# A change to a kernel

A Trainium2 kernel in Tile. Each change is traced through the code before it is run; then its result is given, and at the end why.

## The inputs

From the reference program:

~~~python
kernel_name = 'mk_conv_seq_d2_conv_nchw512_da11cf'
def setup_inputs(seed: int = 0):
    np.random.seed(seed)
    _w = jnp.asarray
    def _rec_inputs():
        import jax
        import jax.numpy as jnp
        _gk = jax.random.key(seed)
        x = -0.0002928 + 1 * jax.random.normal(jax.random.fold_in(_gk, 1), (8, 512, 32, 32), jnp.float32)
        return x
    x = _rec_inputs()
    def _L0_conv_setup():
        import jax, jax.numpy as jnp
        import numpy as np
        import math
        C = 512
        NUM_HEADS = 8
        HEAD_DIM = C // NUM_HEADS
        GROUPS = 8
        EPS = 1e-05
        key = jax.random.key(seed)
        ks = jax.random.split(key, 7)
        B, H, W = (8, 32, 32)
        x = jax.random.normal(ks[0], (B, C, H, W), dtype=jnp.float32)
        gn_scale = jax.random.normal(ks[1], (C,), dtype=jnp.float32) * 0.02 + 1.0
        gn_bias = jax.random.normal(ks[2], (C,), dtype=jnp.float32) * 0.02
        qkv_w = jax.random.normal(ks[3], (3 * C, C), dtype=jnp.float32) / math.sqrt(C)
        qkv_b = jax.random.normal(ks[4], (3 * C,), dtype=jnp.float32) * 0.02
        proj_w = jax.random.normal(ks[5], (C, C), dtype=jnp.float32) / math.sqrt(C)
        proj_b = jax.random.normal(ks[6], (C,), dtype=jnp.float32) * 0.02
        return {'x': x, 'gn_scale': gn_scale, 'gn_bias': gn_bias, 'qkv_w': qkv_w, 'qkv_b': qkv_b, 'proj_w': proj_w, 'proj_b': proj_b}
    _L0_conv_all = _L0_conv_setup()
    _L0_conv_in = {k: v for k, v in _L0_conv_all.items() if k in ('gn_scale', 'gn_bias', 'qkv_w', 'qkv_b', 'proj_w', 'proj_b', )}
    del _L0_conv_all
    def _L1_conv_setup():
        import jax, jax.numpy as jnp
        import numpy as np
        NUM_HEADS = 8
        NUM_GROUPS = 32
        EPS = 1e-05
        key = jax.random.key(seed)
        ks = jax.random.split(key, 7)
        B, C, H, W = (8, 512, 32, 32)
        x = jax.random.normal(ks[0], (B, C, H, W), dtype=jnp.float32)
        gn_w = jnp.ones((C,), dtype=jnp.float32)
        gn_b = jnp.zeros((C,), dtype=jnp.float32)
        qkv_w = jax.random.normal(ks[1], (3 * C, C), dtype=jnp.float32) * (1.0 / np.sqrt(C))
        qkv_b = jnp.zeros((3 * C,), dtype=jnp.float32)
        proj_w = jax.random.normal(ks[2], (C, C), dtype=jnp.float32) * (1.0 / np.sqrt(C))
        proj_b = jnp.zeros((C,), dtype=jnp.float32)
        return {'x': x, 'gn_w': gn_w, 'gn_b': gn_b, 'qkv_w': qkv_w, 'qkv_b': qkv_b, 'proj_w': proj_w, 'proj_b': proj_b}
    _L1_conv_all = _L1_conv_setup()
    _L1_conv_in = {k: v for k, v in _L1_conv_all.items() if k in ('gn_w', 'gn_b', 'qkv_w', 'qkv_b', 'proj_w', 'proj_b', )}
    del _L1_conv_all
    return {
        "x": x,
        "L0_conv_gn_scale": _L0_conv_in["gn_scale"],
        "L0_conv_gn_bias": _L0_conv_in["gn_bias"],
        "L0_conv_qkv_w": _L0_conv_in["qkv_w"],
        "L0_conv_qkv_b": _L0_conv_in["qkv_b"],
        "L0_conv_proj_w": _L0_conv_in["proj_w"],
        "L0_conv_proj_b": _L0_conv_in["proj_b"],
        "L1_conv_gn_w": _L1_conv_in["gn_w"],
        "L1_conv_gn_b": _L1_conv_in["gn_b"],
        "L1_conv_qkv_w": _L1_conv_in["qkv_w"],
        "L1_conv_qkv_b": _L1_conv_in["qkv_b"],
        "L1_conv_proj_w": _L1_conv_in["proj_w"],
        "L1_conv_proj_b": _L1_conv_in["proj_b"],
    }
~~~

## The kernel

This version passes the check below. Parts that the changes do not touch are left out, as marked.

~~~python
import math
from collections import deque
from contextlib import ExitStack
from functools import partial
import concourse.bass as bass
import concourse.tile as tile
from concourse import mybir
from concourse.bass import ts
from concourse.masks import make_identity
F32 = mybir.dt.float32
I32 = mybir.dt.int32
AF = mybir.ActivationFunctionType
ALU = mybir.AluOpType
AX = mybir.AxisListType
DEP = mybir.DependencyInfo(mybir.DependencyClass.Sync, mybir.DependencyReason.DATA)
P = 128
HEADS = 8
EPS = 1e-5
GROUPS = (8, 32)
GAMMA, BETA, QB, KB, VB, PB = range(6)
SUM_MIN, SUM_MAX = 2.0**-20, 2.0**60
def name_of(i):
    return getattr(i, "ins", i).name
def fast_path(ctx, tc, x, qkv_wT, proj_wT, vecs, groups, out, flag):
    nc = tc.nc
    B, C, N = x.shape
    CC = C // P
    D = C // HEADS
    NT = N // P
    FD = 512
    NH = N // FD
    H = P // 2
    FD2 = FD // 2
    BL = 32
    SCALE = 1.0 / math.sqrt(D)
    INNER = {"q": (2, 5, 4, 3), "k": (1, 2, 7, 5, 4, 3), "o": (2, 3, 4)}
    assert D == H and C == FD
    def pool(name, bufs, **kw):
        return ctx.enter_context(tc.tile_pool(name=name, bufs=bufs, **kw))
    const = pool("const", 1)
    wpool = pool("wpool", 1)
# ... lines 42 to 45 left out
    ppool = pool("ppool", 4)
    accpool = pool("accpool", 2)
    tpool = pool("tpool", 1)
    tmppool = pool("tmppool", 1)
    trpool = pool("trpool", 2)
# ... lines 51 to 55 left out
    sbank = [ps.tile([P, 2, FD], F32, tag=f"s{i}", name=f"s{i}") for i in range(2)]
    apair = [ps.tile([P, 2, FD], F32, tag=f"a{i}", name=f"a{i}") for i in range(2)]
    abank = [apair[i // 2][:, i % 2, :] for i in range(4)]
    turns = [t[:, i, :] for i in range(2) for t in (*sbank, *apair)]
    vec = const.tile([P, 2, 6, CC], F32, name="vec")
    gmat = const.tile([P, 2, P], F32, name="gmat")
    ones = const.tile([P, H], F32, name="ones")
    half = const.tile([P, CC], F32, name="half")
    okay = const.tile([P, 2 * BL], F32, name="okay")
    asum = const.tile([P, 2 * B * CC], F32, name="asum")
    inner_left = [
        {
            sel: mids.tile([P, len(ks), 3, P], F32, tag=f"il{sel}{l}", name=f"il{sel}{l}")
# ... lines 69 to 72 left out
    mid = [mids.tile([C, N], F32, tag=f"mid{b}", name=f"mid{b}") for b in range(B)]
    units = [(l, b) for l in range(2) for b in range(B)]
    def gate(*insts):
        n = nc.tensor.nop(nofuse=True)
        n = getattr(n, "ins", n)
        for i in insts:
            tc.add_manual_dep(n, name_of(i), DEP, reason="tiles of the PE run independently")
    def load_x(u, tiles, first=0):
        l, b = units[u]
        src = x[b] if l == 0 else mid[b]
        for c, t in enumerate(tiles, first):
            nc.sync.dma_start(t, src[c * P : (c + 1) * P, :])
    def load_xn(u):
        t = xnpool.tile([P, CC, N], F32, tag="xn", name=f"xn_{u}")
        load_x(u, [t[:, c, :] for c in range(CC)])
        return t
    def load_res(u):
        tiles = [ppool.tile([P, N], F32, tag="p", name=f"x_{u}_{c}") for c in range(CC)]
        load_x(u, tiles)
        return tiles
    def load_weights(l, which=range(3), after=None):
        mats = []
        src = qkv_wT[l].rearrange("(c p) o -> p c o", p=P)
        for i in which:
            a = wpool.tile([P, CC, C], F32, tag=f"w{i}", name=f"w{i}_{l}")
            n = nc.sync.dma_start(a, src[:, :, i * C : (i + 1) * C])
            if after is not None:
                tc.add_manual_dep(
                    getattr(n, "ins", n), name_of(after), DEP, reason="x comes first"
                )
                after = None
            mats.append(a)
        return mats
    def mix_weights(l, mats, engine, first=0):
        lefts, parts = [], []
        add, sub = engine.tensor_add, engine.tensor_sub
        for i, a in enumerate(mats, first):
            a11, a12 = a[:, :2, :FD2], a[:, 2:, :FD2]
            a21, a22 = a[:, :2, FD2:], a[:, 2:, FD2:]
            s1, s2, s4 = (
                wpool.tile([P, 2, FD2], F32, tag=f"s{k}w{i}", name=f"s{k}w{i}_{l}")
                for k in (1, 2, 4)
            )
            parts += [
                partial(add, s1, a21, a22), partial(sub, s2, s1, a11),
                partial(sub, a21, a11, a21), partial(sub, s4, a12, s2),
            ]
            lefts.append({1: a11, 2: a12, 3: s4, 4: a22, 5: s1, 6: s2, 7: a21})
        return lefts, parts
    def mix_right(name, low, high):
        b11, b12 = low[:, :, :FD], low[:, :, FD:]
        b21, b22 = high[:, :, :FD], high[:, :, FD:]
        factors = {1: b11, 2: b21, 3: b22, 7: b12}
        def part(i):
            if i == 0:
                for k, n in ((5, 1), (6, 2), (4, 4)):
                    factors[k] = tpool.tile([P, 2, FD], F32, tag=f"{name[0]}{n}", name=f"{name}_t{n}")
            t1, t2, t4 = (factors[k] for k in (5, 6, 4))
            nc.vector.tensor_sub(
                *((t1, b12, b11), (t2, b22, t1), (t4, b21, t2), (b12, b22, b12))[i]
            )
        return factors, [partial(part, i) for i in range(4)]
    def mix_inner(b, t, engine):
        b11, b12 = b[:, 0, :FD2], b[:, 0, FD2:]
        b21, b22 = b[:, 1, :FD2], b[:, 1, FD2:]
        t1, t2, t3, t4 = (t[:, i, :] for i in range(4))
        sub = engine.tensor_sub
        return {1: b11, 2: b21, 3: b22, 4: t4, 5: t1, 6: t2, 7: t3}, [
            partial(sub, t1, b12, b11), partial(sub, t2, b22, t1),
            partial(sub, t3, b22, b12), partial(sub, t4, b21, t2),
        ]
    def inner_lefts(k, left, made):
        a11, a12 = left[:, 0, :P], left[:, 1, :P]
        a21, a22 = left[:, 0, P:], left[:, 1, P:]
        s1, s2, s4 = made
        return {1: a11, 2: a12, 3: s4, 4: a22, 5: s1, 6: s2, 7: a21}
    def mix_inner_in(b, t, engine):
        sub = engine.tensor_sub
        b11, b12 = b[:, 0, :FD2], b[:, 0, FD2:]
        b21, b22 = b[:, 1, :FD2], b[:, 1, FD2:]
        t1, t2, t4 = (t[:, i, :] for i in range(3))
        sub(t1, b12, b11)
        sub(t2, b22, t1)
        sub(b12, b22, b12)
        sub(t4, b21, t2)
        return {1: b11, 2: b21, 3: b22, 4: t4, 5: t1, 6: t2, 7: b12}
    def mix_inner_left(l, lefts):
        sub = nc.gpsimd.tensor_sub
        def part(sel, n, k, room, after=None):
            left = lefts[sel][k]
            s1, s2, s4 = (room[:, j * P : (j + 1) * P] for j in range(3))
            a11, a12 = left[:, 0, :P], left[:, 1, :P]
            a21, a22 = left[:, 0, P:], left[:, 1, P:]
            first = nc.gpsimd.tensor_add(s1, a21, a22)
            first = getattr(first, "ins", first)
            if after is not None:
                tc.add_manual_dep(first, name_of(after), DEP, reason="spread over attention")
            sub(s2, s1, a11)
            sub(a21, a11, a21)
            sub(s4, a12, s2)
            nc.sync.dma_start(inner_left[l][sel][:, n], room.rearrange("p (s o) -> p s o", s=3))
        return [partial(part, sel, n, k) for sel in lefts for n, k in enumerate(INNER[sel])]
    def left_rooms(name, pool, tag, cols):
        t = pool.tile([P, cols], F32, tag=tag, name=name)
        return [t[:, i : i + 3 * P] for i in range(0, cols - 3 * P + 1, 3 * P)]
    def load_inner_left(u):
        l, _ = units[u]
        flat = vpool.tile([P, NT, C], F32, tag="v", name=f"il_{u}").rearrange("p t o -> p (t o)")
        made, end = {}, 0
        for sel in "qk":
            ks = INNER[sel]
            first, end = end, end + len(ks) * 3 * P
            part = flat[:, first:end].rearrange("p (k s o) -> p k s o", s=3, o=P)
            nc.sync.dma_start(part, inner_left[l][sel])
            made[sel] = {k: [part[:, j, i, :] for i in range(3)] for j, k in enumerate(ks)}
        return made
    def load_proj(l, tag):
        w = wpool.tile([P, CC, C], F32, tag=tag, name=f"wproj_{l}_{tag}")
        nc.sync.dma_start(w, proj_wT[l].rearrange("(c p) o -> p c o", p=P))
        return w
    def norm_parts(u, xs, lo=0, hi=CC):
        l, _ = units[u]
        st = {}
        n = hi - lo
        def work(name):
            return small.tile([P, CC], F32, tag=name, name=f"{name}_{u}_{lo}")[:, :n]
        def stats(c, h):
            if c == lo and h == 0:
                st["stats"] = small.tile([P, CC, NH, 6], F32, tag="stats", name=f"stats_{u}_{lo}")
                st["mv"] = small.tile([P, CC, 2], F32, tag="mv", name=f"mv_{u}_{lo}")[:, :n, :]
            st["last"] = nc.vector.bn_stats(st["stats"][:, c - lo, h, :], xs[:, c, ts(h, FD)])
        def aggregate():
            for c in range(n):
                st["last"] = nc.vector.bn_aggr(
                    st["mv"][:, c, :], st["stats"][:, c, :, :].rearrange("p h s -> p (h s)")
                )
        def grouped(bank, rhs, *after):
            gate(*after)
            for r in range(2):
                rows = slice(r * H, (r + 1) * H)
                nc.tensor.matmul(
                    bank[rows, :n], gmat[rows, l, rows], rhs[rows], start=True, stop=True
                )
        def means(bank, *after):
            grouped(bank, st["mv"][:, :, 0], st["last"], *after)
            mean = st["mean"] = work("mean")
            nc.vector.tensor_copy(mean, bank[:, :n])
            d = work("d")
            nc.vector.tensor_sub(d, st["mv"][:, :, 0], mean)
            d2 = work("d2")
            nc.vector.tensor_mul(d2, d, d)
            e = st["e"] = work("e")
            st["last"] = nc.vector.tensor_add(e, d2, st["mv"][:, :, 1])
        def variances(bank, *after):
            grouped(bank, st["e"], st["last"], *after)
            var = st["var"] = work("var")
            st["last"] = nc.vector.tensor_scalar_add(var, bank[:, :n], EPS)
            y = st["y"] = work("y")
            nc.gpsimd.tensor_tensor(y, var, half[:, :n], ALU.pow)
# ... lines 232 to 247 left out
        def apply(c, h):
            cols = xs[:, c, ts(h, FD)]
            nc.scalar.activation(
                cols, cols, AF.Identity,
                bias=st["shift"][:, c - lo : c - lo + 1], scale=st["scale"][:, c - lo : c - lo + 1],
            )
        def apply_now(c, h):
            cols = xs[:, c, ts(h, FD)]
            nc.vector.tensor_scalar(
                cols, cols, st["scale"][:, c - lo : c - lo + 1], st["shift"][:, c - lo : c - lo + 1],
                ALU.mult, ALU.add,
            )
        return st, stats, aggregate, means, variances, scales, apply, apply_now
    def norm_first(xs, weights, mixing):
        bank = sbank[1][:, 0, :]
        (
            (first, stats_1, aggregate_1, means_1, variances_1, scales_1, apply_1, apply_now_1),
            (second, stats_2, aggregate_2, means_2, variances_2, scales_2, apply_2, apply_now_2),
        ) = (norm_parts(0, xs, lo, lo + 2) for lo in (0, 2))
        def idle_products(n, of=gmat.rearrange("p l m -> p (l m)")):
            for _ in range(n):
                nc.tensor.matmul(
                    sbank[0][:, 0, : 2 * P], of[:, :P], of[:, : 2 * P], start=True, stop=True
                )
        idle_products(3, xs[:, 0, :])
        for h in range(NH):
            stats_1(0, h)
        mixing_w = weights(first["last"])
        for h in range(NH):
            stats_1(1, h)
        aggregate_1()
        stats_2(2, 0)
        means_1(bank)
        idle_products(3)
        stats_2(2, 1)
        variances_1(bank)
        idle_products(4)
        for h in range(NH):
            stats_2(3, h)
        aggregate_2()
        scales_1()
        apply_now_1(0, 0)
        apply_1(1, 0)
        apply_now_1(0, 1)
        apply_1(1, 1)
        means_2(bank, first["last"])
        idle_products(3)
        mixing_w[0]()
        def rest():
            variances_2(bank)
            mixing[0]()
            scales_2()
            for h in (1, 0):
                apply_now_2(2, h)
                apply_2(3, h)
            mixing[1]()
            mixing_w[1]()
        return rest, mixing_w
# ... lines 306 to 322 left out
    def blocks(name, left, right, tokens, c11, others, done, u3_in, summed, inner={}, rests=None,
               u2_in=(trpool, "tr"), between=None, behind=None, p1=None):
        bx, by, bz = apair[0], sbank[0], apair[1]
        sums, taken = [], []
        def products(bank, k, start, stop, between=None):
            block_product(bank, left[k], right[k], tokens, start, stop, between)
        def inner_products(bank, k, first=False):
# ... lines 330 to 340 left out
            }
            def step(j):
                nc.tensor.matmul(
                    dst[j], a[j], b[j], start=j in (1, 5) or first and j in (2, 4),
                    stop=j not in (1, 6), skip_group_check=True,
                )
                if j in to:
                    taken.append(nc.scalar.copy(to[j], dst[j]))
# ... lines 349 to 351 left out
        def fold(rest):
            add = nc.gpsimd.tensor_add
            add(rest[:, 0, FD2:], rest[:, 0, FD2:], rest[:, 1, FD2:])
            add(rest[:, 1, FD2:], rest[:, 1, :FD2], rest[:, 1, FD2:])
        def add_rest(r, h, rest, alone=None):
            if rest is not None:
                fold(rest)
                rests(r, h, rest, alone)
        def work(pool, tag, k):
            sums.append(pool.tile([P, 2, FD], F32, tag=tag, name=f"{k}_{name}"))
            return sums[-1]
# ... lines 363 to 388 left out
        rest = inner_products(bx, 2, fresh)
# ... lines 390 to 404 left out
        rest = inner_products(by, 4)
# ... lines 406 to 410 left out
        rest = inner_products(bz, 3)
# ... lines 412 to 417 left out
    def plain_sum(_, to, bank, more):
        nc.vector.tensor_add(to, bank, more)
    ORDER, ORDER_5, ORDER_1 = (1, 2, 3, 6, 5, 4, 7), (1, 5, 2, 6, 3, 4, 7), (2, 3, 1, 4, 5, 6, 7)
    def room_of(pool, tag):
        return lambda name: pool.tile([P, 2, FD], F32, tag=tag, name=name)
    def inner_of(w, sel, left):
        x, z, s1 = apair[0], apair[1], sbank[1]
# ... lines 425 to 439 left out
    def projections(w, rest, between=None):
        u = w.u
        l, _ = units[u]
        w.last = {"q": [], "k": [], "v": []}
        g = 0
        def done(_):
            nonlocal g
            g += 1
            for part in rest.get(g, ()):
                part()
        early = {"q": {}, "k": {}, "v": {}}
        if between is not None:
            copies = []
            def behind():
                for i, sel, bank, pool, tag in (
                    (1, "k", apair[1], ppool, "p"), (2, "v", sbank[1], rbpool, "rb")
                ):
                    block_product(bank, w.lefts[i][1], w.right[1], sel == "v", True, True)
                    p1 = pool.tile([P, 2, FD], F32, tag=tag, name=f"p1_{sel}_{u}")
                    copies.append(partial(nc.scalar.copy, p1, bank))
                    early[sel]["p1"] = p1
# ... lines 461 to 484 left out
            def summed(r, to, bank, more):
                for i in range(2):
                    pr = 2 * r + i
                    nc.vector.scalar_tensor_tensor(
                        to[:, i, :], bank[:, i, :], vec[:, l, bias, pr : pr + 1], more[:, i, :],
                        ALU.add, ALU.add,
                    )
            def others(r, h, bank, more, part=None):
                for i in range(2):
                    pr = 2 * r + i
                    n = FD if part is None or i == 0 else FD2
                    to, one, two = tiles[pr][:, h * FD : h * FD + n], bank[:, i, :n], more[:, i, :n]
                    w.last[sel].append(
                        nc.vector.tensor_add(to, one, two) if h else
                        nc.vector.scalar_tensor_tensor(
                            to, one, vec[:, l, bias, pr : pr + 1], two, ALU.add, ALU.add
                        )
                    )
            def rests(r, h, rest, alone=None):
                add = nc.gpsimd.tensor_add
                for i in range(2):
                    cols = tiles[2 * r + i][:, ts(h, FD)]
                    if alone is not None and i == 1:
                        add(cols[:, FD2:], alone[:, 1, FD2:], rest[:, 1, FD2:])
                        w.last[sel].append(add(cols[:, :FD2], cols[:, :FD2], rest[:, 1, :FD2]))
                    else:
                        w.last[sel].append(add(cols, cols, rest[:, i, :]))
# ... lines 512 to 518 left out
        def values():
            w.v = vpool.tile([P, NT, C], F32, tag="v", name=f"v_{u}")
            def of_tokens(t):
                return t.rearrange("p a (b o) -> p (a b) o", b=2)
            def v11(bank, more, _):
                to, cols = w.v[:, : NT // 2, :FD2], of_tokens(bank)
                w.last["v"].append(
                    nc.scalar.copy(to, cols) if more is None else
                    nc.vector.tensor_add(to, cols, of_tokens(more))
                )
            def v_others(r, h, bank, more, _=None):
                w.last["v"].append(
                    nc.vector.tensor_add(
                        w.v[:, ts(h, NT // 2), ts(r, FD2)], of_tokens(bank), of_tokens(more)
                    )
                )
# ... lines 535 to 544 left out
        if not w.v_first:
            values()
    def project(w, after):
        l, b = units[w.u]
        dst = mid[b] if l == 0 else out[b]
        g = 0
        def plus(to, o, cols, more):
            return nc.vector.scalar_tensor_tensor(
                to, cols, vec[:, l, PB, o : o + 1], more, ALU.add, ALU.add
            )
        def done(sums):
            nonlocal g
            g += 1
            for i in range(2):
                if g == 2:
                    u2 = sums[1][:, i, :]
                    plus(u2, i, w.res[i][:, FD:], u2)
                elif g == 4:
                    u3 = sums[2][:, i, :]
                    plus(u3, 2 + i, w.res[2 + i][:, FD:], u3)
                elif g == 5:
                    p1 = sums[0][:, i, :]
                    plus(p1, 2 + i, w.res[2 + i][:, :FD], p1)
            after(g)
        results = {}
        def store(o, h):
            nc.sync.dma_start(dst[o * P : (o + 1) * P, ts(h, FD)], results[o, h])
        def c11(bank, *_):
            for i in range(2):
                cols = results[i, 0] = w.res[i][:, :FD]
                plus(cols, i, bank[:, i, :], cols)
        def others(r, h, bank, more, _=None):
            for i in range(2):
                o = 2 * r + i
                results[o, h] = more[:, i, :]
                w.evac[h] = nc.vector.tensor_add(more[:, i, :], bank[:, i, :], more[:, i, :])
                if (r, h) == (1, 1):
                    store(o, h)
        def rests(r, h, rest, _):
            for i in range(2):
                o = 2 * r + i
                cols = results[o, h]
                nc.gpsimd.tensor_add(cols, cols, rest[:, i, :])
                store(o, h)
        w.evac = [None, None]
        x, z, s1 = apair[0], apair[1], sbank[1]
        tmp = room_of(tmppool, "tmp")
        plan = {
            2: (s1, z, ORDER, tmp), 4: (x, s1, ORDER, tmp), 3: (s1, x, ORDER, room_of(accpool, "acc"))
        }
        inner = {k: (*w.inner_o[k], *plan[k]) for k in w.inner_o}
        w.taken = blocks(
            f"o_{w.u}", w.left, w.right_o, False, c11, others, done, (rbpool, "rb"), plain_sum, inner, rests
        )
# ... lines 599 to 601 left out
        def products(g, c):
            o, h = divmod(g, NH)
            nc.tensor.matmul(
                turns[g], w.wproj[:, c, ts(o, P)], w.ao[c // 2][:, c % 2, ts(h, FD)],
                start=(c == 0), stop=(c == CC - 1),
            )
# ... lines 608 to 610 left out
        for part in rest:
# ... lines 612 to 620 left out
    def attention(w, at_step, at_end):
        u = w.u
        w.ao = [
            aopool.tile([P, 2, N], F32, tag=f"ao{i}", name=f"ao_{u}_{i}") for i in range(2)
# ... lines 625 to 627 left out
        state = {"exp": [], "p": [], "free": [[], []], "acc": {}}
        tmps = tmppool.tile([P, 2, FD], F32, tag="tmp", name=f"tmp_{u}")
        def scores(s):
# ... lines 631 to 659 left out
            p = ppool.tile([P, 2, FD], F32, tag="p", name=f"p_{u}_{s}")
# ... lines 661 to 686 left out
        def summed(s, p):
            c, t = divmod(s, NT)
            if t == 0:
                state["first"] = p
                return
            acc = state["acc"].get(c)
            if t == 1:
                acc = accpool.tile([P, 2, FD], F32, tag="acc", name=f"acc_{u}_{c}")
                state["acc"][c] = acc
                nc.vector.tensor_add(acc, state["first"], p)
            else:
                nc.vector.tensor_add(acc, acc, p)
        def evacuate(c):
            pr, qh = divmod(c, NH)
            banks = abank[2 * (c % 2) : 2 * (c % 2) + 2]
            tmp = tmps[:, c % 2, :]
            i0 = nc.scalar.copy(tmp, banks[0])
            i1 = nc.vector.tensor_add(w.ao[pr // 2][:, pr % 2, ts(qh, FD)], banks[1], tmp)
            state["free"][c % 2] = [i0, i1]
        def transposed(c):
            tr = trpool.tile([P, 2, FD], F32, tag="tr", name=f"tr_{u}_{c}")
            nc.vector.transpose(tr, state["acc"].pop(c))
            state["tr"] = tr
        def reduced(c):
            pr, qh = divmod(c, NH)
            if qh == 0:
                state["red"] = small.tile([P, 2, NH, FD // BL], F32, tag="red", name=f"red_{u}_{pr}")
# ... lines 714 to 717 left out
            if qh == NH - 1:
                lt = small.tile([BL, P // BL - 1, 2 * BL], F32, tag="lt", name=f"lt_{u}_{pr}")
# ... lines 720 to 724 left out
        def reciprocals(pr):
            def work(name):
                return small.tile([BL, 2 * BL], F32, tag=name, name=f"{name}_{u}_{pr}", bufs=1)
# ... lines 728 to 739 left out
            drec = dram.tile([2, N], F32, tag="drec", name=f"drec_{u}_{pr}")
# ... lines 741 to 743 left out
            rb = rbpool.tile([P, N], F32, tag="rb", name=f"rb_{u}_{pr}")
# ... lines 745 to 749 left out
        def divide(pr):
            col = u * CC + pr
            nc.vector.scalar_tensor_tensor(
                w.ao[pr // 2][:, pr % 2, :], w.ao[pr // 2][:, pr % 2, :], 1.0, state["rb"], ALU.mult, ALU.mult,
                accum_out=asum[:, col : col + 1],
            )
        def add_bias(pr, h):
            cols = w.ao[pr // 2][:, pr % 2, ts(h, FD)]
            nc.scalar.activation(
                cols, cols, AF.Identity, bias=vec[:, units[u][0], VB, pr : pr + 1]
            )
        follow = {s: [s - 1] for s in range(NT, n_steps)}
        follow.update({s: [s - 2] for s in range(2, NT - 1)})
        follow[NT - 1] = [NT - 3, NT - 2]
        follow[n_steps - 2] = []
        follow[n_steps - 1] = [n_steps - 3, n_steps - 2]
        for s in range(n_steps):
            c, t = divmod(s, NT)
            p = scores(s)
            for done in follow.get(s, ()):
                products(done)
            if t == 0 and c > 0:
                evacuate(c - 1)
                transposed(c - 1)
            if t == 2 and c > 0:
                reduced(c - 1)
            if c % NH == 1 and t == 0 and c > 1:
                reciprocals(c // NH - 1)
            if c % NH == 1 and t == 6 and c > 1:
                divide(c // NH - 1)
            if c % NH == 0 and t in (2, 3) and c > 2:
                add_bias(c // NH - 2, t - 2)
            summed(s, p)
            at_step(s, state)
        products(n_steps - 1)
        at_end()
# ... lines 786 to 790 left out
        def bias_last():
            for h in range(NH):
                add_bias(CC - 1, h)
        w.right_o, mixing = mix_right(f"o_{u}", *w.ao)
        parts = {
            3: [lambda: reciprocals(CC - 1)], 10: [lambda: divide(CC - 1)], 14: [bias_last],
            17: mixing[:2], 21: [mixing[3], mixing[2]],
        }
        w.inner_o = {}
        l, _ = units[u]
        src = inner_left[l]["o"].rearrange("p k s o -> p (k s) o")
        lefts = []
        def load_left():
            n = 2 * FD // P
            t = trpool.tile([P, n, P], F32, tag="tr", name=f"lo_{u}")
            nc.sync.dma_start(t, src[:, :n, :])
            lefts.extend(t[:, i, :] for i in range(n))
        def mix_o(k):
            tag = {2: "x2", 3: "x1", 4: "x4"}[k]
            room = tpool.tile([P, 4, FD2], F32, tag=tag, name=f"ro{k}_{u}")
            if k == INNER["o"][-1]:
                w.inner_o[k] = mix_inner_in(w.right_o[k], room, nc.vector)
                lefts.append(room[:, 3, :P])
                nc.sync.dma_start(lefts[-1], src[:, len(lefts) - 1, :])
            else:
                w.inner_o[k], subs = mix_inner(w.right_o[k], room, nc.vector)
                for part in subs:
                    part()
        def finish():
            for i, k in enumerate(INNER["o"]):
                w.inner_o[k] = (inner_lefts(k, w.left[k], lefts[3 * i : 3 * i + 3]), w.inner_o[k])
        parts[15] = [load_left]
        parts[18] = [partial(mix_o, 2)]
        parts[21] += [partial(mix_o, 4), partial(mix_o, 3)]
        w.finish = finish
        return parts
    xn = xnpool.tile([P, CC, N], F32, tag="xn", name="xn_0")
    tiles = [xn[:, c, :] for c in range(CC)]
    load_x(0, tiles[:2])
    nc.sync.dma_start(gmat, groups.rearrange("l p m -> p l m"))
    load_x(0, tiles[2:], 2)
    nc.sync.dma_start(vec, vecs.rearrange("p (l v c) -> p l v c", l=2, v=6))
    nc.vector.memset(ones, 1.0)
    nc.vector.memset(half, -0.5)
    nc.vector.memset(okay, 1.0)
    right, mixing = mix_right("x_0", xn[:, :2], xn[:, 2:])
    lefts, left_o, mixing_o = [], {}, []
    def first_weights(after):
        made, parts = mix_weights(0, load_weights(0, after=after), nc.vector)
        lefts.extend(made)
        (made,), parts_o = mix_weights(0, [load_proj(0, "wproj")], nc.vector, 3)
        left_o.update(made)
        mixing_o.extend(parts_o)
        return parts
    between, mixing_w = norm_first(xn, first_weights, mixing)
    rest = {g: mixing_w[i : i + 2] for i, g in ((2, 1), (8, 3), (10, 5), (4, 8), (6, 10))}
    rest[12] = mixing_o
    old = None
    for u in range(2 * B):
        w = Unit()
        w.u, w.right, w.lefts, w.inner = u, right, lefts, None
        w.evac_before, w.taken_before = [], []
        rest.setdefault(2, []).extend([mixing[3], mixing[2]])
        for sel in "qk":
            tiles = [
                qkpool.tile([P, N], F32, tag=sel, name=f"{sel}_{u}_{pr}") for pr in range(CC)
            ]
            setattr(w, sel, tiles)
        if u > 0:
            w.made, w.inner, parts = old.made_next, {}, {}
            for k in INNER["q"]:
                room = ppool.tile([P, 4, FD2], F32, tag="p", name=f"r{k}_{u}")
                w.inner[k], parts[k] = mix_inner(right[k], room, nc.gpsimd)
            for k, pr in ((1, 3), (7, 2)):
                room = w.k[pr].rearrange("p (a b) -> p a b", a=4)
                w.inner[k], parts[k] = mix_inner(right[k], room, nc.vector)
            for part in parts[2] + parts[5]:
                part()
            for g, k in ((2, 4), (3, 3), (5, 1), (7, 7)):
                rest.setdefault(g, []).extend(parts[k])
        if u == B - 1:
            coming, made_parts = [], []
            def mix_coming(lo, hi):
                for part in coming[1][lo:hi]:
                    part()
            def first_made():
                made_parts.extend(mix_inner_left(1, dict(zip("qk", coming[0]))))
                for room in left_rooms("lt", trpool, "tr", 2 * FD):
                    made_parts.pop(0)(room)
            rest[14].append(lambda: coming.extend(mix_weights(1, load_weights(1, (0, 1)), nc.vector)))
            for g, lo, hi in ((15, 0, 4), (17, 4, 6), (20, 6, 8)):
                rest.setdefault(g, []).append(partial(mix_coming, lo, hi))
            rest[20].append(first_made)
        if u == 0:
            def first_left_part(i, part):
                part(left_rooms(f"l{i}", tpool, ("o1", "o2", "o4")[i % 3], 2 * FD)[0])
            after = [14] * len(INNER["q"]) + [
                14 + {1: 1, 2: 3, 7: 4, 5: 5, 4: 6, 3: 7}[k] for k in INNER["k"]
            ]
            for i, part in enumerate(mix_inner_left(0, dict(zip("qk", lefts)))):
                rest.setdefault(after[i], []).append(partial(first_left_part, i, part))
        projections(w, rest, between)
        between = None
        if old is not None:
            old.res = load_res(old.u)
        nxt = None
        if u + 1 < 2 * B:
            xn = load_xn(u + 1)
            nxt = norm_parts(u + 1, xn)
            right, mixing = mix_right(f"x_{u + 1}", xn[:, :2], xn[:, 2:])
        else:
            again = load_xn(u)
            w.res = [again[:, c, :] for c in range(CC)]
            w.wproj = load_proj(1, "w0")
        left_parts = []
        if u == B - 1:
            lefts = coming[0]
            rooms = left_rooms("lw2", wpool, "w2", CC * C)
            for k in (1, 2, 4):
                rooms += left_rooms(f"ls{k}", wpool, f"s{k}w2", 2 * FD2)
            made_parts = [
                partial(part, rooms[i % len(rooms)]) for i, part in enumerate(made_parts)
            ]
        def stats_of(*which):
            for i in which if nxt is not None else ():
                nxt[1](i // NH, i % NH)
        if old is not None:
            old.left = left_o
            old.finish()
            stats_after = {3: (0, 1, 2), 4: (3,), 6: (4, 5), 7: (6, 7)}
            def after(g):
                stats_of(*stats_after.get(g, ()))
                if u == B - 1:
                    for part in {3: made_parts[:3], 7: made_parts[3:]}.get(g, ()):
                        part()
            project(old, after)
            if u == B - 1:
                left_v, mixing_w = mix_weights(1, load_weights(1, (2,)), nc.vector, 2)
                lefts = lefts + left_v
                left_parts = [
                    lambda _, i=i: [part() for part in mixing_w[i : i + 2]] for i in (0, 2)
                ]
            w.evac_before, w.taken_before = old.evac, old.taken
            if u == B:
                (left_o,), mixing_o = mix_weights(1, [load_proj(1, "wproj")], nc.vector, 3)
                left_parts = [
                    lambda _, i=i: [part() for part in mixing_o[i : i + 2]] for i in (0, 2)
                ]
        if u % B == 0:
            left_parts = left_parts + [
                lambda step, i=i, part=part: part(
                    left_rooms(f"lo{i}_{u}", tpool, f"o{i}", 2 * FD)[0], step
                )
                for i, part in zip(
                    (1, 2, 4), mix_inner_left(units[u][0], {"o": left_o})
                )
            ]
        def at_step(s, state):
            if nxt is None:
                return
            st, stats, aggregate, means, variances, scales, apply, _ = nxt
            c, t = divmod(s, NT)
            if left_parts and t in (3, 7) and s >= 3 * NT - 1:
                left_parts.pop(0)(state["exp"][-1])
            pair = (c + 1) % 2
            free = state["free"][pair]
            late = int(u == 0)
            if late and NT // 2 <= s < 2 * NT and s % 3 != 2:
                stats_of((s - NT // 2) * 2 // 3)
            if c == 1 + late and t == 1:
                aggregate()
            elif c == 1 + late and t == 3:
                means(abank[2 * pair], *free)
                free[:] = [st["last"]]
            elif c == 1 + late and t == 5:
                variances(abank[2 * pair], *free)
                free[:] = [st["last"]]
            elif c == 2 + late and t == 0:
                scales()
            elif late and 3 <= c < 6 and t in (3, 5, 7):
                i = 3 * (c - 3) + (t - 3) // 2
                if i < CC * NH:
                    apply(i // NH, i % NH)
            elif not late and 2 <= c < 2 + CC and t in (4, 6):
                apply(c - 2, int(t == 6))
            elif c == 2 + CC and t in (2, 5):
                mixing[int(t == 5)]()
        def at_end():
            if u + 1 < 2 * B:
                w.made_next = load_inner_left(u + 1)
        rest = attention(w, at_step, at_end)
        old = w
    both = const.tile([P, 1], F32, name="both")
    def verdict():
        fin = small.tile([P, 2 * B * CC], F32, tag="fin", name="fin", bufs=1)
        nc.vector.tensor_scalar(fin, asum, 0.0, 0.0, ALU.mult, ALU.is_equal)
        low = small.tile([P, 2], F32, tag="low", name="low", bufs=1)
        nc.vector.tensor_reduce(low[:, 0:1], fin, AX.X, ALU.min)
        nc.vector.tensor_reduce(low[:, 1:2], okay, AX.X, ALU.min)
        nc.vector.tensor_mul(both, low[:, 0:1], low[:, 1:2])
    project_last(old, [part for g in (3, 10, 14) for part in rest[g]] + [verdict])
    nc.tensor.matmul(turns[0][:1, :1], both, ones[:, :1], start=True, stop=True)
    nc.scalar.copy(flag, turns[0][:1, :1])
def general_path(ctx, tc, x, qkv_wT, proj_wT, vecs, groups, out):
    nc = tc.nc
    B, C, N = x.shape
    CC = C // P
    D = C // HEADS
    NT = N // P
    FD = 512
    NH = N // FD
    QC = 256
    KT = FD // P
    SCALE = 1.0 / math.sqrt(D)
    def pool(name, bufs, **kw):
        return ctx.enter_context(tc.tile_pool(name="g" + name, bufs=bufs, **kw))
# ... lines 1007 to 1012 left out
    ppool = pool("ppool", 2)
# ... lines 1014 to 1017 left out
    def bank(name):
        return ps_1.tile([P, FD], F32, tag="bank", name="g" + name)
    vec = const.tile([P, 2, 6, CC], F32, name="gvec")
    nc.sync.dma_start(vec, vecs.rearrange("p (l v c) -> p l v c", l=2, v=6))
    gmat = const.tile([P, 2, P], F32, name="ggmat")
    nc.sync.dma_start(gmat, groups.rearrange("l p m -> p l m"))
    wqkv, wproj = [], []
    for l in range(2):
        w = const.tile([P, CC, 3 * C], F32, name=f"gwqkv_{l}")
        nc.sync.dma_start(w, qkv_wT[l].rearrange("(c p) o -> p c o", p=P))
        wqkv.append(w)
        w = const.tile([P, CC, C], F32, name=f"gwproj_{l}")
        nc.sync.dma_start(w, proj_wT[l].rearrange("(c p) o -> p c o", p=P))
        wproj.append(w)
    ident = const.tile([P, P], F32, name="gident")
    make_identity(nc, ident)
    def group_norm(l, xs):
        def work(name, *shape):
            return small.tile([P, *(shape or (CC,))], F32, tag=name, name=f"g{name}_{l}")
# ... lines 1037 to 1060 left out
        s1 = work("s1")
        nc.vector.tensor_mul(s1, var, r0)
        s2 = work("s2")
# ... lines 1064 to 1075 left out
        for c in range(CC):
            t = xnpool.tile([P, N], F32, tag="xn", name=f"gxn_{l}_{c}")
# ... lines 1078 to 1082 left out
    def layer(l, b, xs):
        xn = group_norm(l, xs)
        vT = []
        for t in range(NT):
# ... lines 1087 to 1092 left out
            v = vpool.tile([P, C], F32, tag="v", name=f"gv_{l}_{t}")
# ... lines 1094 to 1096 left out
        for pr in range(CC):
            q = qkpool.tile([P, N], F32, tag="q", name=f"gq_{l}_{pr}")
            k = qkpool.tile([P, N], F32, tag="k", name=f"gk_{l}_{pr}")
            ao = aopool.tile([P, N], F32, tag="ao", name=f"gao_{l}_{pr}")
# ... lines 1101 to 1119 left out
            for chunk in range(N // QC):
                pav = bank(f"pav_{l}_{pr}_{chunk}")
                for j in range(2):
                    rows = slice(j * D, (j + 1) * D)
                    pts = ptpool.tile([P, NT, QC], F32, tag="pts", name=f"gpts_{l}_{pr}_{chunk}_{j}")
                    for col in range(QC // P):
                        i = chunk * (QC // P) + col
                        name = f"{l}_{pr}_{i}_{j}"
                        s = ps_s.tile([P, N], F32, tag="s", name=f"gs_{name}")
# ... lines 1129 to 1133 left out
                        nmax = small.tile([P, 1], F32, tag="nmax", name=f"gnmax_{name}")
                        nc.vector.tensor_reduce(nmax, s, AX.X, ALU.max, negate=True)
                        p = ppool.tile([P, N], F32, tag="p", name=f"gp_{name}")
                        sums = small.tile([P, 1], F32, tag="sums", name=f"gsums_{name}")
                        nc.scalar.activation(p, s, AF.Exp, bias=nmax, accum_out=sums)
                        rsum = small.tile([P, 1], F32, tag="rsum", name=f"grsum_{name}")
# ... lines 1140 to 1170 left out
    with tc.For_i(0, B, 1) as b:
        xs = []
        for c in range(CC):
            t = xpool.tile([P, N], F32, tag="x", name=f"gx_{c}")
# ... lines 1175 to 1182 left out
def attention_blocks_kernel(tc, x, qkv_wT, proj_wT, vecs, groups, out):
    nc = tc.nc
    with tc.tile_pool(name="flag", bufs=1) as keep:
        flag = keep.tile([1, 1], I32, name="flag")
        with ExitStack() as ctx:
            ctx.enter_context(tc.manual_schedule())
            fast_path(ctx, tc, x, qkv_wT, proj_wT, vecs, groups, out, flag)
        good = nc.values_load(flag[0:1, 0:1], min_val=0, max_val=P)
        with tc.If(good < P, preferred_fallthrough_block=False):
            with ExitStack() as ctx:
                general_path(ctx, tc, x, qkv_wT, proj_wT, vecs, groups, out)
def kernel(**inputs):
# ... lines 1195 to 1198 left out
    B, C, H, W = given["x"].shape
# ... lines 1200 to 1222 left out
    aps = {
        name: nc.dram_tensor(name, a.shape, mybir.dt.from_np(a.dtype), kind="ExternalInput").ap()
        for name, a in arrays.items()
    }
    out = nc.dram_tensor("out_dram", (B, C, H * W), F32, kind="ExternalOutput").ap()
# ... lines 1228 to 1240 left out
~~~

## The check

Each version is built for the chip and then run in the instruction-level simulator with its race detector on. The run must end, and the outputs must be finite and agree with the reference within bounds. A version can fail by a data race, a semaphore race, a deadlock, NaN or inf, wrong values, a read of memory that it has not written, or a refusal by the build. The simulator fills memory that was never written with NaN and refuses most reads of bytes that still belong to an earlier tile. Tile gives a tile its slot at its first write; tiles of one tag take their slots in the order in which the code first writes them, while other ready work may be reordered; a deadlock over slots is found when the kernel is built.

## Change 1, to the kernel above

~~~diff
--- before.py
+++ after.py
@@ -158,9 +158,9 @@
         return {1: b11, 2: b21, 3: b22, 4: t4, 5: t1, 6: t2, 7: b12}
     def mix_inner_left(l, lefts):
         sub = nc.gpsimd.tensor_sub
-        def part(sel, n, k, room, after=None):
+        def part(sel, n, k, room, after=None, later=None):
             left = lefts[sel][k]
-            s1, s2, s4 = (room[:, j * P : (j + 1) * P] for j in range(3))
+            s1, s2, s4 = room
             a11, a12 = left[:, 0, :P], left[:, 1, :P]
             a21, a22 = left[:, 0, P:], left[:, 1, P:]
             first = nc.gpsimd.tensor_add(s1, a21, a22)
@@ -170,11 +170,18 @@
             sub(s2, s1, a11)
             sub(a21, a11, a21)
             sub(s4, a12, s2)
-            nc.sync.dma_start(inner_left[l][sel][:, n], room.rearrange("p (s o) -> p s o", s=3))
+            def out():
+                for j in range(3):
+                    nc.sync.dma_start(inner_left[l][sel][:, n, j, :], room[j])
+            if later is None:
+                out()
+            else:
+                later.append(out)
         return [partial(part, sel, n, k) for sel in lefts for n, k in enumerate(INNER[sel])]
     def left_rooms(name, pool, tag, cols):
         t = pool.tile([P, cols], F32, tag=tag, name=name)
-        return [t[:, i : i + 3 * P] for i in range(0, cols - 3 * P + 1, 3 * P)]
+        slices = [t[:, i : i + P] for i in range(0, cols, P)]
+        return [slices[i : i + 3] for i in range(0, len(slices) - 2, 3)]
     def load_inner_left(u):
         l, _ = units[u]
         flat = vpool.tile([P, NT, C], F32, tag="v", name=f"il_{u}").rearrange("p t o -> p (t o)")
@@ -803,15 +810,23 @@
         def load_left():
             n = 2 * FD // P
             t = trpool.tile([P, n, P], F32, tag="tr", name=f"lo_{u}")
-            nc.sync.dma_start(t, src[:, :n, :])
             lefts.extend(t[:, i, :] for i in range(n))
+            if u == B:
+                w.making = mix_inner_left(l, {"o": left_o})
+            else:
+                nc.sync.dma_start(t, src[:, :n, :])
+        def make_left(i):
+            w.making[i](lefts[3 * i : 3 * i + 3], later=behind_loads)
         def mix_o(k):
             tag = {2: "x2", 3: "x1", 4: "x4"}[k]
             room = tpool.tile([P, 4, FD2], F32, tag=tag, name=f"ro{k}_{u}")
             if k == INNER["o"][-1]:
                 w.inner_o[k] = mix_inner_in(w.right_o[k], room, nc.vector)
                 lefts.append(room[:, 3, :P])
-                nc.sync.dma_start(lefts[-1], src[:, len(lefts) - 1, :])
+                if u == B:
+                    make_left(2)
+                else:
+                    nc.sync.dma_start(lefts[-1], src[:, len(lefts) - 1, :])
             else:
                 w.inner_o[k], subs = mix_inner(w.right_o[k], room, nc.vector)
                 for part in subs:
@@ -820,6 +835,8 @@
             for i, k in enumerate(INNER["o"]):
                 w.inner_o[k] = (inner_lefts(k, w.left[k], lefts[3 * i : 3 * i + 3]), w.inner_o[k])
         parts[15] = [load_left]
+        if u == B:
+            parts[20] = [partial(make_left, 0), partial(make_left, 1)]
         parts[18] = [partial(mix_o, 2)]
         parts[21] += [partial(mix_o, 4), partial(mix_o, 3)]
         w.finish = finish
@@ -845,7 +862,7 @@
     between, mixing_w = norm_first(xn, first_weights, mixing)
     rest = {g: mixing_w[i : i + 2] for i, g in ((2, 1), (8, 3), (10, 5), (4, 8), (6, 10))}
     rest[12] = mixing_o
-    old = None
+    old, behind_loads = None, []
     for u in range(2 * B):
         w = Unit()
         w.u, w.right, w.lefts, w.inner = u, right, lefts, None
@@ -868,24 +885,27 @@
                 part()
             for g, k in ((2, 4), (3, 3), (5, 1), (7, 7)):
                 rest.setdefault(g, []).extend(parts[k])
+        if u == B + 1:
+            for g, part in zip((9, 10, 12, 13), mixing_o):
+                rest.setdefault(g, []).append(part)
         if u == B - 1:
-            coming, made_parts = [], []
+            coming = []
             def mix_coming(lo, hi):
                 for part in coming[1][lo:hi]:
                     part()
-            def first_made():
-                made_parts.extend(mix_inner_left(1, dict(zip("qk", coming[0]))))
-                for room in left_rooms("lt", trpool, "tr", 2 * FD):
-                    made_parts.pop(0)(room)
             rest[14].append(lambda: coming.extend(mix_weights(1, load_weights(1, (0, 1)), nc.vector)))
             for g, lo, hi in ((15, 0, 4), (17, 4, 6), (20, 6, 8)):
                 rest.setdefault(g, []).append(partial(mix_coming, lo, hi))
-            rest[20].append(first_made)
         if u == 0:
             def first_left_part(i, part):
-                part(left_rooms(f"l{i}", tpool, ("o1", "o2", "o4")[i % 3], 2 * FD)[0])
+                tag = ("o1", "o2", "o4")[i % 3]
+                part(left_rooms(f"l{i}", tpool, tag, 2 * FD)[0])
             after = [14] * len(INNER["q"]) + [
                 14 + {1: 1, 2: 3, 7: 4, 5: 5, 4: 6, 3: 7}[k] for k in INNER["k"]
+            ]
+            rest[13] = [
+                partial(first_left_part, i, part)
+                for i, part in enumerate(mix_inner_left(0, {"o": left_o}))
             ]
             for i, part in enumerate(mix_inner_left(0, dict(zip("qk", lefts)))):
                 rest.setdefault(after[i], []).append(partial(first_left_part, i, part))
@@ -898,18 +918,22 @@
             xn = load_xn(u + 1)
             nxt = norm_parts(u + 1, xn)
             right, mixing = mix_right(f"x_{u + 1}", xn[:, :2], xn[:, 2:])
+            for transfer in behind_loads:
+                transfer()
+            behind_loads.clear()
         else:
             again = load_xn(u)
             w.res = [again[:, c, :] for c in range(CC)]
             w.wproj = load_proj(1, "w0")
-        left_parts = []
+        left_parts = {}
         if u == B - 1:
             lefts = coming[0]
             rooms = left_rooms("lw2", wpool, "w2", CC * C)
             for k in (1, 2, 4):
                 rooms += left_rooms(f"ls{k}", wpool, f"s{k}w2", 2 * FD2)
             made_parts = [
-                partial(part, rooms[i % len(rooms)]) for i, part in enumerate(made_parts)
+                partial(part, rooms[i % len(rooms)])
+                for i, part in enumerate(mix_inner_left(1, dict(zip("qk", lefts))))
             ]
         def stats_of(*which):
             for i in which if nxt is not None else ():
@@ -921,37 +945,25 @@
             def after(g):
                 stats_of(*stats_after.get(g, ()))
                 if u == B - 1:
-                    for part in {3: made_parts[:3], 7: made_parts[3:]}.get(g, ()):
+                    for part in made_parts[:3] if g == 3 else ():
                         part()
             project(old, after)
             if u == B - 1:
                 left_v, mixing_w = mix_weights(1, load_weights(1, (2,)), nc.vector, 2)
                 lefts = lefts + left_v
-                left_parts = [
-                    lambda _, i=i: [part() for part in mixing_w[i : i + 2]] for i in (0, 2)
-                ]
+                left_parts = {(c, NT - 1): part for c, part in enumerate(made_parts[3:])}
+                for c, i in ((2, 0), (4, 2)):
+                    left_parts[c, 3] = lambda _, i=i: [part() for part in mixing_w[i : i + 2]]
             w.evac_before, w.taken_before = old.evac, old.taken
             if u == B:
                 (left_o,), mixing_o = mix_weights(1, [load_proj(1, "wproj")], nc.vector, 3)
-                left_parts = [
-                    lambda _, i=i: [part() for part in mixing_o[i : i + 2]] for i in (0, 2)
-                ]
-        if u % B == 0:
-            left_parts = left_parts + [
-                lambda step, i=i, part=part: part(
-                    left_rooms(f"lo{i}_{u}", tpool, f"o{i}", 2 * FD)[0], step
-                )
-                for i, part in zip(
-                    (1, 2, 4), mix_inner_left(units[u][0], {"o": left_o})
-                )
-            ]
         def at_step(s, state):
             if nxt is None:
                 return
             st, stats, aggregate, means, variances, scales, apply, _ = nxt
             c, t = divmod(s, NT)
-            if left_parts and t in (3, 7) and s >= 3 * NT - 1:
-                left_parts.pop(0)(state["exp"][-1])
+            if (c, t) in left_parts:
+                left_parts[c, t](state["exp"][-1])
             pair = (c + 1) % 2
             free = state["free"][pair]
             late = int(u == 0)
~~~

### Trace

1. Hunks in order.
- `mix_inner_left`: `room` becomes a list of three [P, P] slices. Three DMAs to `inner_left[l][sel][:, n, j, :]` replace one, or go to `later`.
- `left_rooms`: returns groups of three slices.
- `load_left`, `make_left`, `mix_o`, `parts[20]`: for `u == B`, the "o" factors are made in place in tag `tr` (trpool, 2 slots) and in `room[:, 3, :P]`.
- `behind_loads`: a list that is drained after `load_xn` and `mix_right`.
- `u == B + 1`: the four `mixing_o` parts go to groups 9, 10, 12, 13.
- `u == B - 1` before projections: `first_made` is removed, with its two `tr` rooms.
- `u == 0`: the "o" parts go to `rest[13]`, in tpool tags o1, o2, o4.
- `u == B - 1` after projections: ten `made_parts` over `rooms` from tags w2, s1w2, s2w2, s4w2. Three run in `after(3)`, seven in `left_parts` at `(c, NT - 1)`, and `mixing_w` at (2,3) and (4,3).
- `at_step`: looks up `left_parts` by `(c, t)`.

2. `left_rooms` counts. For 1024 columns there are 8 slices, `range(0, 6, 3)` gives 0 and 3, so two rooms. For 2048 there are 16 slices, `range(0, 14, 3)` gives 0, 3, 6, 9, 12, so five rooms. For 512 there are 4 slices and one room. The old formula gave the same 2, 5 and 1. Source `room[j]` is [P, P], and the destination `[:, n, j, :]` of a [P, len(ks), 3, P] tile is [P, P]. The shapes agree.

3. Layer 0 "o" parts. Are the outer sums written before they are read? `first_weights` fills `left_o` while `norm_first` is traced. `rest[12] = mixing_o` writes s1, s2, a21 and s4, and `rest[13]` reads s4 of them one group later. Key 13 was unused in `rest`, whose keys were 1, 3, 5, 8, 10, 12 and 2, so the assignment loses nothing. Rooms o1, o2, o4 are then taken again by the q parts at 14 in code order. Each earlier room ends with its own three DMAs, issued before the next tile's first write. That order can be met with one slot.

4. Layer 1 "o" parts. At `u == B` `left_o` and `mixing_o` are rebound after `project(old)` of unit B-1, which still uses the layer 0 values. The four parts run at groups 9, 10, 12, 13 of unit B+1. `load_left` at 15 builds `w.making` from the current `left_o`, and `make_left` 0 and 1 run at 20. At 21 `mix_o(4)` appends the ninth slice, and `make_left(2)` takes `lefts[6:9]`. `mix_inner_in` uses only `t[:, 0..2]`, so index 3 is free. The write precedes `old.finish()`, which follows `projections`. The `tr` tile's first write moves from 15 to 20. How it falls between the `tr` tiles of `blocks` depends partly on omitted lines, and no fault is claimed there.

5. `behind_loads`. The nine transfers are issued in iteration B+1, before `project(old)`, so their sources still hold the factors. The next reader, `load_left` of unit B+1, runs in the projections of B+2. It reads the DRAM tile after the writes in code order. Closed.

6. Now iteration `u == B - 1 = 7`. `INNER["q"]` has 4 entries and `INNER["k"]` 6, so `made_parts` has 10. Rooms: `left_rooms("lw2", wpool, "w2", CC * C)` gives indices 0 to 4, and `s1w2`, `s2w2`, `s4w2` give 5, 6, 7. By `rooms[i % len(rooms)]`:
- parts 0, 1, 2 use rooms 0, 1, 2 (w2), traced during `project(old)` at g == 3;
- parts 3, 4 use rooms 3, 4 (w2), at c = 0 and 1;
- parts 5, 6, 7 use s1w2, s2w2, s4w2, at c = 2, 3, 4;
- parts 8, 9 use rooms 0, 1 (w2) again, at c = 5 and 6.
The call `left_parts[c, t](state["exp"][-1])` fills `after` positionally, and `later` stays None, so `out()` issues its DMAs at once on `nc.sync`.

7. Question: who holds tag w2 between part 2 and part 3? After `project(old, after)` comes `left_v, mixing_w = mix_weights(1, load_weights(1, (2,)), nc.vector, 2)`. Inside `load_weights`, `a = wpool.tile([P, CC, C], F32, tag=f"w{i}", ...)` with i = 2 asks for tag w2, and `nc.sync.dma_start(a, ...)` writes it on the spot. `wpool = pool("wpool", 1)` has one slot per tag. The slot is held by `lw2`, first written by part 0 at g == 3.

8. When can `lw2` be released? A tile's release depends on all of its accessors. Parts 3, 4, 8 and 9 access `lw2` and are traced inside `attention(w, at_step, at_end)`, which comes after the load. In the old code parts 2 to 9 all ran in `after(3)` and `after(7)`, during `project(old)`, so every `lw2` access preceded the load. The move lost that order.

9. Could later code be run ahead of the load to free the slot? The load of `w2_1` and parts 3 to 9's `inner_left` DMAs are all on `nc.sync`, and the load is ahead of them in the code. `fast_path` runs under `tc.manual_schedule()`. The load needs the slot, the slot needs the DMAs out of rooms 3, 4, 0 and 1, and these stand behind the load on the same queue. Parts 3 onward also carry a manual dependency on `state["exp"][-1]` of attention, so they cannot move before the attention steps. The wait closes on itself.

10. A second cycle of the same kind: `mixing_w[0:2]` at (2, 3) first writes the new `s1w2` and `s2w2` tiles. The old ones hold rooms 5 and 6. Is the old room written before? Part 5 runs at (2, 7), after (2, 3), and part 6 at (3, 7). For `s1w2` and `s2w2` the room's first write comes after the matrix tile's. Those rooms would then have to wait for the left factors of layer 1's v, which are in use from unit B on. Part 7, at (4, 7), follows the write of `s4w2` at (4, 3) likewise. Each would stall attention ahead of the projections that read those sums.

11. Remaining places. `left_parts` as a dict has keys with c 0 to 6 at t = 7 plus (2,3) and (4,3), all within 64 steps. `w.made_next` at the end of attention reads `inner_left[1]` after the parts in code order. No further operand is illegal: GpSimd subtracts and DMAs touch SBUF and DRAM only.

12. Weighing. The `w2` slot conflict does not depend on timing: one slot, a new tile first written while the earlier one still has later accessors behind it. It should surface when slots are allocated during the build, before any value is computed. Seeing it as an access to a replaced tile is the lesser alternative. The forecast is a slot deadlock found at build.

Verdict before the run: it deadlocks (chance of passing: 4 in 100).

### Result

The version deadlocked.

~~~text
DeadlockException: Deadlock detected!
Tile w2_1_11033 (needed by I-11034, InstDMACopy from kernel.py::98) is waiting for a slot of tag 'w2' of pool 'wpool' (bufs=1); all of that tag's slots are held by lw2_10906.
Tile p_7_24_11429 (needed by I-11430, InstActivation from kernel.py::668) is waiting for a slot of tag 'p' of pool 'ppool' (bufs=4); all of that tag's slots are held by p_7_20_11368, p_7_21_11382, p_7_22_11395, p_7_23_11409.
If the tiles on a line above must be live at the same time, raise bufs= for their tag or give some of them another tag.
  line 1240, in kernel: with tile.TileContext(nc) as tc:
~~~

## Trying a fix

Steps 7 to 9 found this: `w2_1_11033` is the unit 7 load, and `lw2_10906` holds the one slot. The `p_7_20` to `p_7_24` line follows from `mixing_w` waiting at step 19. Step 10's s1w2, s2w2, s4w2 rooms need the same cure.

~~~diff
--- before.py
+++ after.py
@@ -930,8 +930,9 @@
             lefts = coming[0]
             rooms = left_rooms("lw2", wpool, "w2", CC * C)
-            for k in (1, 2, 4):
-                rooms += left_rooms(f"ls{k}", wpool, f"s{k}w2", 2 * FD2)
+            def made_late(i, part, step):
+                tag = ("o1", "o2", "o4")[i % 3]
+                part(left_rooms(f"lm{i}", tpool, tag, 2 * FD)[0], step)
             made_parts = [
-                partial(part, rooms[i % len(rooms)])
+                partial(part, rooms[i]) if i < 3 else partial(made_late, i, part)
                 for i, part in enumerate(mix_inner_left(1, dict(zip("qk", lefts))))
             ]
~~~

Only parts 0 to 2 still use `lw2`, and all precede the w2 load. Parts 3 to 9 take fresh o1, o2, o4 tiles, idle during unit 7's attention; their 1024 columns do not enlarge those tags. The s tags serve only the matrices. The remaining risk is a fault hidden so far in unit 9, where the `tr` tile is first written at group 20 among left-out lines. A pass is likelier than not. Chance of passing: 77 in 100.

The patched version passed the check.

The run confirms that the patched version is built and passes the simulator; it was not run on a chip. The patch cures the fault for the check: `lw2` ends before the w2 load, and parts 3 to 9 still run in attention, so none of the change is given up. Only the s-tag rooms and the w2 rooms of parts 3, 4, 8 and 9 go; parts 0 to 2 keep theirs in w2. That the o tags are idle there was read from the printed lines alone. Moving parts 5, 6 and 7 off the s tags was not tested alone. The printed code shows no other place to mend.

## Why change 1 failed

The rule is from the code and the message: `wpool = pool("wpool", 1)` gives a tag one slot, and a tile keeps it until its last accessor. An access that can run only after some work has had the next tile therefore cannot free the slot for that tile. Here parts 8 and 9, at steps 47 and 55 of attention, come after `mixing_w` at step 19, which reads the new w2 tile. In the original kernel every user of `lw2` ran in `after(3)` or `after(7)` of `project(old)`, ahead of the load.

On a chip. The build stops while the instructions are being ordered, so no program exists and nothing reaches a chip.

The trace in hindsight. The forecast of a slot deadlock at build was right. Steps 7, 8 and 9 decided it, and they hold. Step 9 closed the cycle over `nc.sync` and the dependency on `state["exp"][-1]`. The message does not show the `nc.sync` half. It shows tag `p` as another blocked link, which the trace did not foresee; the path through `mixing_w` and `summed` on the vector engine likely explains it, though the message names no vector instruction. By that path the cycle closes through parts 8 and 9 even without the order on `nc.sync`.

Step 10's order is present in the code: `s1w2` is written at (2,3) and its room at (2,7). Step 10 is wrong to say that the old tiles of these tags hold rooms 5 and 6: a slot is given at the first write, so these rooms hold none at (2,3). The order is the reverse of the w2 case, since the room waits there for the matrix tile. The message does not name it, and its effect alone was not run. The patched version drops the `ls` rooms, so it lacks that order. Step 4 left the `tr` order open over omitted lines; the pass settles it for the simulator.

To carry over. When work on a scratch tile is moved to a later phase, list every user of that tile and find the first write of the next tile that needs its slot. Users that all come before this write are safe from this fault. A user that comes after it is a deadlock if it depends on that write, be it through data, through another slot or through work queued behind the write or behind a reader of the next tile.
